# A change to a kernel

A Trainium2 kernel in raw Bass for eight cores. Each change is traced through the code before it is run; then its result is given, and at the end why.

## The inputs

From the reference program:

~~~python
kernel_name = 'mk_dlrm_tower_d1_rec_r8_b6b7fd'
~~~

The reference program's inputs, by name, type and shape, before any split over the cores:

~~~text
dense_ctx: float32 [1024, 16]
ids: int32 [1024, 32]
tbl_0: float32 [1250, 16]
tbl_1: float32 [1000, 16]
tbl_2: float32 [1250, 16]
tbl_3: float32 [12500, 16]
tbl_4: float32 [12500, 16]
tbl_5: float32 [1250, 16]
tbl_6: float32 [12500, 16]
tbl_7: float32 [125000, 16]
tbl_8: float32 [1000, 16]
tbl_9: float32 [12500, 16]
tbl_10: float32 [1000, 16]
tbl_11: float32 [1000, 16]
tbl_12: float32 [12500, 16]
tbl_13: float32 [12500, 16]
tbl_14: float32 [12500, 16]
tbl_15: float32 [1250, 16]
tbl_16: float32 [125000, 16]
tbl_17: float32 [125000, 16]
tbl_18: float32 [12500, 16]
tbl_19: float32 [125000, 16]
tbl_20: float32 [12500, 16]
tbl_21: float32 [1250, 16]
tbl_22: float32 [1250, 16]
tbl_23: float32 [1250, 16]
tbl_24: float32 [1000, 16]
tbl_25: float32 [12500, 16]
tbl_26: float32 [1250, 16]
tbl_27: float32 [12500, 16]
tbl_28: float32 [125000, 16]
tbl_29: float32 [125000, 16]
tbl_30: float32 [125000, 16]
tbl_31: float32 [1250, 16]
W_top1: float32 [272, 512]
b_top1: float32 [512]
W_top2: float32 [512, 256]
b_top2: float32 [256]
W_top3: float32 [256, 1]
L0_rec_W0: float32 [128, 1024]
L0_rec_b0: float32 [128]
L0_rec_W1: float32 [128, 2048]
L0_rec_b1: float32 [128]
L0_rec_W2: float32 [128, 2048]
L0_rec_b2: float32 [128]
~~~

## The kernel

This version passes the check below. Parts that the changes do not touch are left out, as marked.

~~~python
from contextlib import ExitStack
import concourse.bass as bass
from concourse import mybir
F32 = mybir.dt.float32
F32R = mybir.dt.float32r
I32 = mybir.dt.int32
ALU = mybir.AluOpType
ACT = mybir.ActivationFunctionType
AXIS = mybir.AxisListType
CORES = 8
FIELDS, EMB, P = 32, 16, 128
# ... lines 12 to 28 stand in the diff
INSIDE = {"1B": "0C", "1C": "0D", "1D": "0E"}
LAST = MAIN[-1]
# ... lines 31 to 84 stand in the diff
        def sb(name, shape, dt=F32):
            return ctx.enter_context(nc.sbuf_tensor(name, shape, dt))
        def ps(name, shape):
            return ctx.enter_context(nc.psum_tensor(name, shape, F32))
        def sem(name):
            return ctx.enter_context(nc.semaphore(name))
        NS, NN = len(SPLIT), len(NATIVE)
# ... lines 92 to 101 stand in the diff
        zlo = sb("zlo", [P, S_RING, 2 * WIDE], F32R)
        z16 = sb("z16", [96, WIDE])
        z16s = sb("z16s", [96, WIDE], F32R)
        w0 = sb("w0", [P, 4, P])
        w16 = sb("w16", [96, P])
        w16s = sb("w16s", [96, P], F32R)
        w_hi = sb("w_hi", [P, 2, 2 * NS, P], F32R)
        w_lo = sb("w_lo", [P, 2, 2 * NS, P], F32R)
        w_nat = sb("w_nat", [P, 2, 2 * NN, P])
        bias = sb("bias", [P, 3])
        kept = [sb(f"kept_{c}", [P, 2, WIDE]) for c in "ab"]
        zsum = sb("zsum", [P, 2, SAMPLES])
# ... lines 114 to 120 stand in the diff
        unused = xrep[1][:, :, :].rearrange("p t n -> p (t n)")
        warm = z_ring[:, Z_RING - 1, 0:P]
        w_stage = [unused[:, 0:stage].rearrange("p (t o) -> p t o", o=P),
                   xrep[0][:, 0:NS, WIDTH[0]:WIDTH[0] + 2 * P]]
# ... lines 125 to 163 stand in the diff
        top_in = sem("top_in")
        rows_made = sem("rows_made")
        rows_in = [sem(f"rows_in_{c}") for c in NAMES.lower()]
# ... lines 167 to 181 stand in the diff
        wlo_ready = sem("wlo_ready")
        z_ready = sem("z_ready")
# ... lines 184 to 186 left out
        pe_done = sem("pe_done")
# ... lines 188 to 196 left out
        a1_dve = sem("a1_dve")
        a2_act = sem("a2_act")
# ... lines 199 to 204 stand in the diff
            return z_ring[:, RING.index((step, i)) % Z_RING, 0:2 * WIDTH[chunk(step)]]
        def slot(step, i):
            return S_ITEMS.index((step, i)) % S_RING
        def hi_of(step, i):
            return zhi[:, slot(step, i), 0:2 * WIDTH[chunk(step)]]
        def lo_of(step, i):
            return zlo[:, slot(step, i), 0:2 * WIDTH[chunk(step)]]
        def before(items, item, n):
# ... lines 213 to 219 stand in the diff
        def low_slot_free(eng, step, i):
            old = before(S_ITEMS, (step, i), S_RING)
            if old:
                eng.wait_ge(pe_done, PE[old[0], f"L{old[1]}"])
        def as_staged(w, n):
            return w[:, n].rearrange("p (t k) o -> p t (k o)", k=2) if n else w[:, n]
        block = ctx.enter_context(nc.Block())
        @block.sync
        def _(sp):
# ... lines 229 to 312 stand in the diff
            sp.wait_ge(out_stored, 16)
        TOP_LOADS = 7
        @block.gpsimd
# ... lines 316 to 322 stand in the diff
                    ).then_inc(rows_in[q], 16)
            def low(step, i):
                pool.wait_ge(hi_ready, HI[step, i])
                low_slot_free(pool, step, i)
                nc.gpsimd.tensor_tensor(lo_of(step, i), z_pair_of(step, i),
                                        hi_of(step, i).bitcast(F32), ALU.subtract).then_inc(lo_pool_ready, 1)
            def sum_part(step):
                q, part = chunk(step), layer(step) - 1
# ... lines 331 to 333 left out
                width = WIDTH[q] // 2
                for n in range(3):
                    nc.gpsimd.tensor_tensor(v[:, 0:width], v[:, 0:width], v[:, width:2 * width],
# ... lines 337 to 343 stand in the diff
            GATHERS_AFTER = {"1A": (0, 8), "2A": (0, 0, 4)}
            SUM_AT = {"2A": "1A", "1B": "2A", "1C": "1B", "2B": "1C", "1D": "2B", "2C": "1D", "1E": "2C",
                      "2D": "1E", "2E": "2D"}
            pool.wait_ge(ids_in, 16)
            nc.gpsimd.tensor_tensor(
                rows[...], ids[:, 0, :], ids[:, 1, :], ALU.add).then_inc(rows_made, 1)
            pool.wait_ge(rows_made, 1)
# ... lines 351 to 357 stand in the diff
                        gathers += GATHERS_AFTER[step][k]
                    if i == RELU_AFTER and step in SUM_AT:
                        sum_part(SUM_AT[step])
            assert gathers == GATHERS
        @block.scalar
# ... lines 363 to 372 stand in the diff
                if old:
                    act.wait_ge(pe_done, PE[old[0], f"H{old[1]}"])
                    low_made(act, *old)
                copy(hi_of(step, i), z_pair_of(step, i)).then_inc(hi_ready, 1)
            def high16(step):
                act.wait_ge(z_ready, Z[step, "16"])
                if chunk(step):
                    act.wait_ge(pe_done, PE["0" + NAMES[chunk(step) - 1], "16"])
                w = WIDTH[chunk(step)]
                copy(z16s[:, 0:w], z16[:, 0:w]).then_inc(hi_ready, 1)
# ... lines 383 to 389 stand in the diff
                        act.wait_ge(sum_pool, SUM["2" + NAMES[c - 2]])
                    nc.scalar.activation(v[:, 1, :], yy[:, :], ACT.Relu,
                                         bias=bias[:, 2:3]).then_inc(y_read, 1)
                    return
                on, off = (up, down) if n == 0 else (down, up)
                to = h[c]
                if n == 0 and h_bank[c] in h_bank[:c]:
                    act.wait_ge(z_ready, Z["2" + NAMES[h_bank.index(h_bank[c])], Z_ORDER[-1]])
                nc.scalar.activation(to[on, :], yy[on, :], ACT.Relu, bias=bias[on, n:n + 1])
                nc.scalar.activation(to[off, :], yy[on, :], ACT.Relu,
                                     bias=bias[on, n:n + 1]).then_inc(h_ready, 1)
                if c >= 2 and n == 0:
# ... lines 402 to 443 stand in the diff
                nc.scalar.activation(a1[:, m, :], top1_bank[m][:, 0:SAMPLES], ACT.Relu,
                                     bias=tb1[:, m:m + 1]).then_inc(a1_act, 1)
            act.wait_ge(top2_done, 1)
            nc.scalar.activation(a2[:, 0, :], top2_bank[0][:, 0:SAMPLES], ACT.Relu,
                                 bias=tb2[:, 0:1]).then_inc(a2_act, 1)
        @block.vector
        def _(dve):
            def slot_free(step, i):
                old = before(RING, (step, i), Z_RING)
                if not old:
                    return
# ... lines 455 to 461 stand in the diff
            def z_pair(step, i):
                c, n = chunk(step), layer(step)
                if i == Z_ORDER[0]:
                    dve.wait_ge(h_ready, H[f"{n - 1}{step[1]}"])
                if n == 1:
                    dve.wait_ge(xrep_in[c % 2][i // 2], 32 * (c // 2 + 1))
                slot_free(step, i)
                nc.vector.tensor_tensor(
                    z_pair_of(step, i).rearrange("p (t n) -> p t n", t=2),
                    xrep[c % 2][:, 2 * i:2 * i + 2, 0:WIDTH[c]],
                    h[c][:, None, :].to_broadcast([P, 2, WIDTH[c]]), ALU.mult).then_inc(z_ready, 1)
            def low(step, i):
                dve.wait_ge(hi_ready, HI[step, i])
# ... lines 475 to 512 stand in the diff
            dve.wait_ge(w0_in, 3 * 16)
            nc.vector.tensor_tensor(w0[...], w0[...], w0m, ALU.add).then_inc(w0_ready, 1)
            dve.wait_ge(w16_in, 3 * 16)
            nc.vector.tensor_tensor(w16[...], w16[...], w16m, ALU.add).then_inc(w0_ready, 1)
            dve.wait_ge(whi_ready, 1)
            dve.wait_ge(w0_ready, 2)
# ... lines 519 to 555 stand in the diff
            for m in (1, 3):
                dve.wait_ge(top1_done, m + 1)
                nc.vector.tensor_scalar(a1[:, m, :], top1_bank[m][:, 0:SAMPLES], tb1[:, m:m + 1], 0.0,
                                        ALU.add, ALU.max).then_inc(a1_dve, 1)
            dve.wait_ge(top2_done, 2)
            nc.vector.tensor_scalar(a2[:, 1, :], top2_bank[1][:, 0:SAMPLES], tb2[:, 1:2], 0.0,
                                    ALU.add, ALU.max).then_inc(a2_dve, 1)
            dve.wait_ge(top3_done, 1)
# ... lines 564 to 598 stand in the diff
                    pe.wait_ge(y_read, Y[old])
            def layer0(step):
                y_free(step)
                yy, width = y_of(step), WIDTH[chunk(step)]
                for i in range(2):
                    pe.wait_ge(z_ready, Z[step, i])
                    for k in range(2):
                        op = nc.tensor.matmul(yy, w0[:, 2 * i + k, :],
                                              z_pair_of(step, i)[:, k * width:(k + 1) * width],
                                              start=(i == 0 and k == 0), stop=False)
                    op.then_inc(pe_done, 1)
                pe.wait_ge(lo_dve_ready, LO_DVE[step, "16"])
                nc.tensor.matmul(yy, w16s[:, :], z16s[:, 0:width], start=False, stop=True).then_inc(pe_done, 1)
# ... lines 612 to 618 stand in the diff
                    terms = [(w_nat[:, n, 2 * at + k, :], z_pair_of(step, i), k) for k in range(2)]
                else:
                    at = SPLIT.index(i)
                    if kind == "H":
                        pe.wait_ge(hi_ready, HI[step, i])
# ... lines 624 to 628 left out
                for t, (w, z, k) in enumerate(terms):
                    op = nc.tensor.matmul(y_of(step), w, z[:, k * width:(k + 1) * width],
                                          start=(first and t == 0),
                                          stop=(final and t == len(terms) - 1))
# ... lines 633 to 655 stand in the diff
                if step == "2A":
                    pe.wait_ge(native_in[1], 16)
                    pe.wait_ge(wlo_ready, 3)
# ... lines 659 to 665 stand in the diff
                        if m == 3:
# ... lines 667 to 680 stand in the diff
                nc.tensor.matmul(top1_bank[m][:, 0:SAMPLES], t1[:, 1, m * P:(m + 1) * P], zsum[:, 1, :],
# ... lines 682 to 700 left out
def kernel(**inputs):
# ... lines 702 to 708 left out
    w0 = a["L0_rec_W0"].reshape(P, FIELDS, FIELDS)
# ... lines 710 to 716 left out
    low = np.arange(16)
# ... lines 718 to 724 left out
    first = np.array([sum(sizes[:f]) for f in range(FIELDS)], np.int32)
# ... lines 726 to 729 left out
    first = laid_out(np.broadcast_to(first, (SAMPLES, FIELDS)))
    ids = [np.stack([laid_out(v), first], axis=1) for v in a["ids"].reshape(CORES, SAMPLES, FIELDS)]
    part = np.arange(P)
    takes = [part, part + 16] + [part + part // FIELDS + 4 * j for j in range(4)]
    select = np.zeros((FIELDS, SLOTS, P), np.float32)
    select[np.stack(takes) % FIELDS, np.arange(SLOTS)[:, None], part[None, :]] = 1
    shared = {
        "table": np.concatenate([a[f"tbl_{f}"] for f in range(FIELDS)]),
        "eye": np.concatenate([np.tile(np.eye(CHUNK_S[0], dtype=np.float32), (GROUPS[0], 1)),
                               np.repeat(np.eye(GROUPS[0], dtype=np.float32), CHUNK_S[0], axis=0)], axis=1),
        "ident": np.eye(P, dtype=np.float32), "select": select,
        "w0": tiles(w0[:, rows, near]), "w0m": tiles(mirror),
# ... lines 742 to 762 left out
~~~

## The check

Each version is built for the chip and then run in the instruction-level simulator with its race detector on. The run must end, and the outputs must be finite and agree with the reference within bounds. A version can fail by a data race, a semaphore race, a deadlock, NaN or inf, wrong values, a read of memory that it has not written, or a refusal by the build. The simulator fills memory that was never written with NaN and refuses most reads of bytes that still belong to an earlier tile.

## Change 1, to the kernel above

~~~diff
--- before.py
+++ after.py
@@ -12,17 +12,19 @@
 HALF = P // 2
 BATCH = 1024
 SAMPLES = BATCH // CORES
-CHUNK_S = (16, 32, 32, 32, 16)
+CHUNK_S = (4,) * (SAMPLES // 4)
 CHUNKS = len(CHUNK_S)
 START = [sum(CHUNK_S[:c]) for c in range(CHUNKS)]
-WIDTH = [s * EMB for s in CHUNK_S]
-WIDE = max(WIDTH)
 GROUPS = [P // s for s in CHUNK_S]
 PER_GROUP = [FIELDS // g for g in GROUPS]
-GATHER_AT = [sum(PER_GROUP[:c]) for c in range(CHUNKS + 1)]
-GATHERS = GATHER_AT[-1]
+QUAD = CHUNK_S[0]
+GATHERS = CHUNKS
 NAMES = "ABCDE"
-COPIES = P // FIELDS
+SPAN = (16, 32, 32, 32, 16)
+BEGIN = [sum(SPAN[:c]) for c in range(len(SPAN))]
+WIDTH = [s * EMB for s in SPAN]
+WIDE = max(WIDTH)
+GATHER_AT = [b // QUAD for b in BEGIN] + [GATHERS]
 PAIRS = FIELDS // 4
 DENSE, TOP1, TOP2 = 16, 512, 256
 MAIN = ("0A", "1A", "0B", "2A", "1B", "1C", "2B", "1D", "2C", "1E", "2D", "2E")
@@ -31,54 +33,79 @@
 STEPS = tuple(s for m in MAIN for s in (m, INSIDE.get(m)) if s)
 RELU_ORDER = tuple(s for m in MAIN for s in (INSIDE.get(m), m) if s)
 Z_ORDER = (2, 0, 1, 3, 4, 5, 6, 7)
-CUT = {"1B": 3, "1C": 5, "1D": 5}
-class Share:
-    def __init__(self, dve, pe, pool):
-        self.dve, self.pe, self.pool = dve.split(), pe.split(), pool
-        self.dve_lows = tuple(int(x[1:]) for x in self.dve if x[0] == "d")
-        self.split = tuple(i for i in Z_ORDER if i in self.dve_lows + pool)
-        self.native = tuple(i for i in Z_ORDER if i not in self.split)
-    def lows_until(self, i):
-        return sum(x[0] == "d" for x in self.dve[:self.dve.index(f"z{i}") + 2])
-FIRST = Share("z2 z0 z1 z3 d1 z4 z5 z6 d5 z7 d6", "N2 H0 H1 H3 L1 N4 H5 H6 L0 N7 L5 L3 L6", (0, 3))
-FIVE = Share("z2 z0 z1 z3 d1 z4 z5 z6 z7 d6", "N2 H0 H1 H3 L1 N4 L0 H5 H6 L3 N7 L6 L5", (0, 3, 5))
-SIX = Share("z2 z0 z1 z3 d1 z4 z5 z6 z7 d6", "H2 H0 H1 H3 L2 L1 N4 L0 H5 H6 N7 L3 L6 L5", (2, 0, 3, 5))
-SEVEN = Share("z2 z0 z1 z3 d1 z4 z5 z6 d4 z7 d6", "H2 H0 H1 H3 L2 L1 H4 L0 H5 H6 L4 N7 L3 L6 L5",
-              (2, 0, 3, 5))
-SIX_POOL = Share("z2 z0 z1 z3 d1 z4 z5 z6 z7", "H2 H0 H1 H3 L2 L1 N4 L0 H5 H6 N7 L3 L5 L6", (2, 0, 3, 5, 6))
-SHARE = {"1A": FIRST, "2A": FIVE, "1B": SIX, "1C": SIX_POOL, "2B": SIX, "1D": SIX_POOL, "2C": SIX,
-         "1E": FIVE, "2D": SIX, "2E": SEVEN}
-SPLIT = tuple(i for i in range(PAIRS) if any(i in s.split for s in SHARE.values()))
-NATIVE = tuple(i for i in range(PAIRS) if any(i in s.native for s in SHARE.values()))
+DVE_ORDER = {
+    "0A": "sA xA aA qA bA lA w1 sB",
+    "1A": "z2 z0 xB z1 z3 d1 z4 qB z5 z6 aB d5 z7 bB sC d6",
+    "0B": "lB w2",
+    "2A": "z2 z0 xC z1 z3 d1 z4 z5 qC z6 z7 d6",
+    "1B": "z2 aC z0 z1 bC z3 d1 z4 lC z5 z6 sD z7 d6",
+    "1C": "z2 xD z0 z1 qD z3 d1 aD z4 z5 bD z6 lD z7",
+    "2B": "z2 z0 z1 z3 d1 z4 z5 z6 sE z7 d6",
+    "1D": "z2 xE z0 z1 qE z3 d1 aE z4 z5 bE z6 lE z7",
+    "2C": "z2 z0 z1 z3 d1 z4 z5 z6 z7 d6",
+    "1E": "z2 z0 z1 z3 d1 z4 z5 z6 z7 d6",
+    "2D": "z2 z0 z1 z3 d1 z4 z5 z6 z7 d6",
+    "2E": "z2 z0 z1 z3 d1 z4 z5 z6 d4 z7 d6",
+}
+PE_ORDER = {
+    "0A": "eA fA gA tA",
+    "1A": "N2 H0 H1 eB H3 L1 N4 H5 fB H6 L0 N7 gB L5 L3 L6",
+    "0B": "tB",
+    "2A": "N2 H0 H1 eC H3 L1 N4 L0 H5 H6 fC L3 N7 L6 L5",
+    "1B": "H2 H0 gC H1 H3 L2 L1 N4 tC L0 H5 H6 N7 L3 L6 L5",
+    "1C": "H2 H0 eD H1 H3 fD L2 L1 N4 gD L0 H5 H6 tD N7 L3 L5 L6",
+    "2B": "H2 H0 H1 H3 L2 L1 N4 L0 H5 H6 N7 L3 L6 L5",
+    "1D": "H2 H0 eE H1 H3 fE L2 L1 N4 gE L0 H5 H6 tE N7 L3 L5 L6",
+    "2C": "H2 H0 H1 H3 L2 L1 N4 L0 H5 H6 N7 L3 L6 L5",
+    "1E": "N2 H0 H1 H3 L1 N4 L0 H5 H6 L3 N7 L6 L5",
+    "2D": "H2 H0 H1 H3 L2 L1 N4 L0 H5 H6 N7 L3 L6 L5",
+    "2E": "H2 H0 H1 H3 L2 L1 H4 L0 H5 H6 L4 N7 L3 L6 L5",
+}
+ACT_ORDER = {
+    "0A": "xA cA w1 tA r0A xB",
+    "1A": "h0 h1 cB h3 h5 h6 w2",
+    "0B": "tB r1A",
+    "2A": "r0B xC h0 h1 cC h3 h5 h6",
+    "1B": "h2 h0 h1 h3 r2A h5 tC h6 r0C xD",
+    "1C": "h2 h0 cD h1 h3 r1B h5 h6 tD r0D",
+    "2B": "h2 h0 h1 h3 r1C h5 h6 xE",
+    "1D": "h2 h0 cE h1 h3 r2B h5 h6 tE r0E",
+    "2C": "h2 h0 h1 h3 r1D h5 h6",
+    "1E": "h0 h1 h3 r2C h5 h6",
+    "2D": "h2 h0 h1 h3 r1E h5 h6",
+    "2E": "h2 h0 h1 h3 r2D h4 h5 h6 r2E",
+}
+POOL_ORDER = {"1A": (0, 3), "2A": (0, 3, 5), "1B": (2, 0, 3, 5), "1C": (2, 0, 3, 5, 6), "2B": (2, 0, 3, 5),
+              "1D": (2, 0, 3, 5, 6), "2C": (2, 0, 3, 5), "1E": (0, 3, 5), "2D": (2, 0, 3, 5), "2E": (2, 0, 3, 5)}
 RELU_AFTER = 3
 Z_RING, S_RING, Y_BANKS = 8, 5, 3
-WARM_GATHER, WARM_TURNED, WARM_SELECTED, WARM_FIRST, WARM_SECOND = 25, 4, 2, 6, 8
-TURN = {"0A": 1, "1A": 2, "2A": 3, "1C": 4}
-TURN_AFTER = {"1A": "L3", "2A": "H6", "1C": "H5"}
-X4, ROT16, ROT = 0, 1, 2
-SLOTS = 6
 def layer(step):
     return int(step[0])
 def chunk(step):
     return NAMES.index(step[1])
-def in_order(layer0, rest, cut):
-    items = []
-    for s in MAIN:
-        own = [(s, k) for k in (layer0 if layer(s) == 0 else rest(s))]
-        n = cut(s) if s in INSIDE else len(own)
-        items += own[:n] + [(INSIDE[s], k) for k in layer0 if s in INSIDE] + own[n:]
-    return items
-def tally(items):
-    return {item: n + 1 for n, item in enumerate(items)}
-RING = in_order((0, 1), lambda s: Z_ORDER, lambda s: Z_ORDER.index(CUT[s]) + 1)
-S_ITEMS = in_order((), lambda s: SHARE[s].split, lambda s: 0)
-Z = tally(in_order((0, "16", 1), lambda s: Z_ORDER, lambda s: Z_ORDER.index(CUT[s]) + 1))
-PE = tally(in_order((0, 1, "16"), lambda s: SHARE[s].pe, lambda s: SHARE[s].pe.index(f"H{CUT[s]}") + 1))
-HI = tally(in_order(("16",), lambda s: SHARE[s].split, lambda s: SHARE[s].split.index(CUT[s]) + 1))
-LO_DVE = tally(in_order(("16",), lambda s: SHARE[s].dve_lows, lambda s: SHARE[s].lows_until(CUT[s])))
-LO_POOL = tally(in_order((), lambda s: SHARE[s].pool, lambda s: 0))
+def pairs(order, kinds):
+    return [(s, int(word[1:])) if word[1:].isdigit() else ("0" + word[1:], kinds[word[0]])
+            for s in MAIN for word in order[s].split() if word[0] in kinds]
+def tally(named):
+    return {item: n + 1 for n, item in enumerate(named)}
+SPLIT_OF = {s: tuple(int(w[1:]) for w in ACT_ORDER[s].split() if w[0] == "h") for s in MAIN}
+NATIVE_OF = {s: tuple(i for i in Z_ORDER if i not in SPLIT_OF[s]) for s in MAIN if layer(s)}
+SPLIT = tuple(i for i in range(PAIRS) if any(i in SPLIT_OF[s] for s in MAIN))
+NATIVE = tuple(i for i in range(PAIRS) if any(i in NATIVE_OF[s] for s in MAIN if layer(s)))
+RING = pairs(DVE_ORDER, {"z": None, "a": 0, "b": 1})
+Z = tally(pairs(DVE_ORDER, {"z": None, "a": 0, "q": "16", "b": 1}))
+S_ITEMS = pairs(ACT_ORDER, {"h": None})
+HI = tally(pairs(ACT_ORDER, {"h": None, "t": "16"}))
+LO_DVE = tally(pairs(DVE_ORDER, {"d": None, "l": "16"}))
+LO_POOL = tally([(s, i) for s in MAIN if layer(s) for i in POOL_ORDER[s]])
+PE = tally([item for s in MAIN for word in PE_ORDER[s].split() if word[0] in "NHLt"
+            for item in ([("0" + word[1:], k) for k in (0, 1, "16")] if word[0] == "t" else [(s, word)])])
 H = tally([s for s in RELU_ORDER if layer(s) < 2])
 Y = tally(RELU_ORDER)
+WARM_GATHER, WARM_FIRST, WARM_SECOND = 40, 6, 8
+X4, ROT16, ROT = 0, 1, 2
+SLOTS = 6
+SELECTED = {"e": (X4, ROT16), "f": (ROT, ROT + 1), "g": (ROT + 2, ROT + 3)}
 def build(nc, ids_d, table_d, eye_d, ident_d, select_d, w0_d, w0m_d, w16_d, w16m_d, w_split_d, w_native_d, bias_d,
           dense_d, top_w1, top_b1, top_w2, top_b2, top_w3, out_d):
     with ExitStack() as ctx:
@@ -92,10 +119,12 @@
         ids = sb("ids", [P, 2, GATHERS], I32)
         rows = sb("rows", [P, GATHERS], I32)
         gathered = sb("gathered", [P, GATHERS, EMB])
-        eye = sb("eye", [P, CHUNK_S[0] + GROUPS[0]])
-        ident = sb("ident", [P, P])
-        xt = sb("xt", [P, CHUNKS, P])
-        x0 = sb("x0", [P, SLOTS, WIDE])
+        eye = sb("eye", [P, QUAD + FIELDS])
+        early = sb("early", [P, 2, WIDE])
+        rounded = sb("rounded", [P, 2 * WIDE + SLOTS * P], F32R)
+        t2 = sb("t2", [P, 4, TOP2])
+        td = sb("td", [DENSE, TOP1])
+        dense = sb("dense", [DENSE, SAMPLES])
         xrep = [sb(f"xrep_{c}", [P, FIELDS // 2, WIDE]) for c in "ab"]
         z_ring = sb("z_ring", [P, Z_RING, 2 * WIDE])
         zhi = sb("zhi", [P, S_RING, 2 * WIDE], F32R)
@@ -114,7 +143,7 @@
         t3 = sb("t3", [P, 2])
         tb1 = sb("tb1", [P, 4])
         tb2 = sb("tb2", [P, 2])
-        a1 = sb("a1", [P, 4, SAMPLES])
+        a1 = gathered[:, :, :].rearrange("p n e -> p (n e)").rearrange("p (k n) -> p k n", k=4)
         a2 = sb("a2", [P, 2, SAMPLES])
         y_out = sb("y_out", [1, SAMPLES])
         stage = 2 * NS * P
@@ -125,39 +154,37 @@
         w0m = unused[:, stage:stage + 4 * P].rearrange("p (j o) -> p j o", j=4)
         w16m = unused[0:96, stage + 4 * P:stage + 5 * P]
         n = stage + 5 * P
-        select_stage = unused[0:FIELDS, n:n + SLOTS * P].rearrange("p (s o) -> p s o", o=P)
-        n += SLOTS * P
-        x = unused[0:FIELDS, n:n + WIDTH[0]]
-        n += WIDTH[0]
-        spread = unused[:, n:n + EMB * FIELDS].rearrange("p (e f) -> p e f", f=FIELDS)
-        top = x0[:, :, :].rearrange("p s n -> p (s n)")
-        n1, n2 = 2 * TOP1, 2 * TOP1 + 4 * TOP2
-        t1 = top[:, 0:n1].rearrange("p (k n) -> p k n", k=2)
-        t2 = top[:, n1:n2].rearrange("p (k n) -> p k n", k=4)
-        td = top[0:DENSE, n2:n2 + TOP1]
-        dense = top[0:DENSE, n2 + TOP1:n2 + TOP1 + SAMPLES]
-        select = zhi[0:FIELDS, 0, 0:SLOTS * P].rearrange("p (s o) -> p s o", o=P)
-        x_hi, x_lo = zhi[0:FIELDS, 1, 0:WIDTH[0]], zlo[0:FIELDS, 1, 0:WIDTH[0]]
-        x_dram = [nc.dram_tensor(f"x_dram_{c}", [2 * FIELDS, WIDTH[c]], F32, kind="Internal").ap()
-                  for c in range(CHUNKS)]
+        select_stage = unused[:, n:n + SLOTS * P]
+        t1 = early[:, :, :]
+        x4, spread = early[:, 0, :], early[:, 1, :]
+        x_hi, x_lo = rounded[:, 0:WIDE], rounded[:, WIDE:2 * WIDE]
+        select = rounded[:, 2 * WIDE:2 * WIDE + SLOTS * P].rearrange("p (s o) -> p s o", o=P)
+        x_dram = [nc.dram_tensor(f"x_dram_{c}", [FIELDS, WIDTH[c]], F32, kind="Internal").ap()
+                  for c in range(len(SPAN))]
         y_all = ps("y", [P, Y_BANKS, WIDE])
         y = [y_all[:, n, :] for n in range(Y_BANKS)]
-        h_all = ps("h", [P, 4, WIDE])
+        h_all = ps("h", [P, 3, WIDE])
         h_bank = (0, 1, 2, 0, 1)
         h = [h_all[:, n, 0:w] for n, w in zip(h_bank, WIDTH)]
-        spare = h_all[:, 3, :]
-        turned = ps("turned", [P, WIDE])
-        selected_pair = [y_all[:, 1:3, 0:WIDTH[0]], h_all[:, 2:4, 0:WIDTH[0]]]
-        selected_slot = [bank[:, 0:WIDTH[0]] for bank in
-                         (h_all[:, 0, :], h_all[:, 1, :], y[1], y[2], h_all[:, 2, :], spare)]
+        picked = ps("picked", [P, 2, WIDE])
+        def bank_of(c, slot):
+            if c == 0:
+                bank = {X4: h_all[:, 1, :], ROT16: h_all[:, 2, :], ROT: picked[:, 0, :], ROT + 1: picked[:, 1, :],
+                        ROT + 2: y[1], ROT + 3: y[2]}[slot]
+            else:
+                bank = picked[:, slot % 2, :]
+            return bank[:, 0:WIDTH[c]]
+        def banks_of(c, i):
+            return (picked if c or i == 0 else y_all[:, 1:3, :])[:, :, 0:WIDTH[c]]
         def y_of(step):
             return y[STEPS.index(step) % Y_BANKS][:, 0:WIDTH[chunk(step)]]
-        top1_bank = [spare, turned[:, :], h[2], y_of("1E")]
+        top1_bank = [picked[:, 0, :], picked[:, 1, :], h[2], y_of("1E")]
         top2_bank = [h[4], h[3]]
         top3_bank = y_of("2D")
         ids_in = sem("ids_in")
         w0_in = sem("w0_in")
         w16_in = sem("w16_in")
+        select_in = sem("select_in")
         bias_in = sem("bias_in")
         split_in = [sem(f"split_in_{n}") for n in (1, 2)]
         native_in = [sem(f"native_in_{n}") for n in (1, 2)]
@@ -167,15 +194,11 @@
         warm_ready = sem("warm_ready")
         select_ready = sem("select_ready")
         spread_ready = sem("spread_ready")
-        turned_ready = sem("turned_ready")
-        x_ready = sem("x_ready")
         x_hi_ready = sem("x_hi_ready")
         x_lo_ready = sem("x_lo_ready")
         selected = sem("selected")
         x4_ready = sem("x4_ready")
-        xt_ready = sem("xt_ready")
         x_stored = sem("x_stored")
-        x0_in = sem("x0_in")
         xrep_in = [[sem(f"xrep_in_{c}{q}") for q in range(4)] for c in "ab"]
         w0_ready = sem("w0_ready")
         whi_ready = sem("whi_ready")
@@ -199,6 +222,8 @@
         a2_dve = sem("a2_dve")
         y_out_ready = sem("y_out_ready")
         out_stored = sem("out_stored")
+        def selection(c, slot):
+            return SLOTS * c + slot + 1
         SUMS = [(s, layer(s) - 1) for s in STEPS if layer(s) and s != LAST]
         SUM = {s: n + 1 for n, (s, _) in enumerate(SUMS)}
         def z_pair_of(step, i):
@@ -213,7 +238,7 @@
             at = items.index(item) - n
             return items[at] if at >= 0 else None
         def low_made(eng, step, i):
-            if i in SHARE[step].pool:
+            if i in POOL_ORDER[step]:
                 eng.wait_ge(lo_pool_ready, LO_POOL[step, i])
             else:
                 eng.wait_ge(lo_dve_ready, LO_DVE[step, i])
@@ -229,84 +254,53 @@
             sp.dma_start(ids[...], ids_d).then_inc(ids_in, 16)
             for to, src in ((eye[...], eye_d), (w0[...], w0_d), (w0m, w0m_d)):
                 sp.dma_start(to, src).then_inc(w0_in, 16)
-            for to, src in ((w16[...], w16_d), (w16m, w16m_d), (select_stage, select_d)):
+            sp.dma_start(select_stage, bass.AP(tensor=select_d.tensor, offset=0,
+                                               ap=[[SLOTS * P, FIELDS], [0, QUAD], [1, SLOTS * P]])
+                         ).then_inc(select_in, 16)
+            for to, src in ((w16[...], w16_d), (w16m, w16m_d)):
                 sp.dma_start(to, src).then_inc(w16_in, 16)
+            sp.wait_ge(rows_in[0], 16 * (GATHER_AT[1] - GATHER_AT[0]))
             sp.dma_start(w_stage[0], w_split_d[:, 0]).then_inc(split_in[0], 16)
-            for to, src in ((bias[...], bias_d), (ident[...], ident_d)):
-                sp.dma_start(to, src).then_inc(bias_in, 16)
-            sp.wait_ge(rows_in[0], 16 * PER_GROUP[0])
-            sp.dma_start(w_stage[1], w_split_d[:, 1].rearrange("p (t k) o -> p t (k o)", k=2)
-                         ).then_inc(split_in[1], 16)
-            def x_rows(q, row, steps):
-                return bass.AP(tensor=x_dram[q].tensor, offset=row * WIDTH[q],
-                               ap=[[step * WIDTH[q], n] for step, n in steps] + [[1, WIDTH[q]]])
+            sp.dma_start(bias[...], bias_d).then_inc(bias_in, 16)
             def replicate(q, n):
                 for j in range(2):
                     sp.dma_start(xrep[q % 2][HALF * j:HALF * (j + 1), 4 * n:4 * n + 4, 0:WIDTH[q]],
-                                 x_rows(q, 8 * n + j, [(0, HALF), (2, 4)])
+                                 bass.AP(tensor=x_dram[q].tensor, offset=(8 * n + j) * WIDTH[q],
+                                         ap=[[0, HALF], [2 * WIDTH[q], 4], [1, WIDTH[q]]])
                                  ).then_inc(xrep_in[q % 2][n], 16)
-            def fetch_first():
-                sp.wait_ge(x_ready, 1)
-                sp.dma_start(x_dram[0][0:FIELDS, :], x).then_inc(x_stored, 16)
-                sp.dma_start(w_nat[:, 0], w_native_d[:, 0]).then_inc(native_in[0], 16)
-                sp.wait_ge(x_stored, 16)
-                for n in (1, 0):
-                    replicate(0, n)
             def store(q):
-                sp.wait_ge(xt_ready, q)
-                for r in range(2):
-                    sp.dma_start(bass.AP(tensor=x_dram[q].tensor, offset=r * FIELDS * WIDTH[q],
-                                         ap=[[CHUNK_S[q], PER_GROUP[q] * EMB],
-                                             [PER_GROUP[q] * WIDTH[q], GROUPS[q]], [1, CHUNK_S[q]]]),
-                                 xt[0:PER_GROUP[q] * EMB, q, :].rearrange("p (j b) -> p j b", j=GROUPS[q])
-                                 ).then_inc(x_stored, 16)
-            def fetch_x0(q):
-                sp.wait_ge(z_ready, Z["0" + NAMES[q - 1], 1])
-                sp.wait_ge(x_stored, 16 + 32 * q)
-                for r in range(COPIES):
-                    part = slice(FIELDS * r, FIELDS * (r + 1))
-                    sp.dma_start(x0[part, X4:ROT, 0:WIDTH[q]], x_rows(q, 0, [(1, FIELDS), (16, 2)])
-                                 ).then_inc(x0_in, 16)
-                    sp.dma_start(x0[part, ROT:SLOTS, 0:WIDTH[q]], x_rows(q, r, [(1, FIELDS), (4, 4)])
-                                 ).then_inc(x0_in, 16)
+                sp.wait_ge(x4_ready, q + 1)
+                sp.dma_start(x_dram[q], x4[0:FIELDS, 0:WIDTH[q]]).then_inc(x_stored, 16)
             def fetch_xrep(q, quarters=(1, 0, 2, 3)):
+                sp.wait_ge(x_stored, 16 * (q + 1))
                 for n in quarters:
                     if q >= 2:
                         sp.wait_ge(z_ready, Z["2" + NAMES[q - 2], 2 * n + 1])
                     replicate(q, n)
-            fetch_first()
-            replicate(0, 2)
+            store(0)
+            sp.dma_start(w_nat[:, 0], w_native_d[:, 0]).then_inc(native_in[0], 16)
+            fetch_xrep(0)
+            sp.dma_start(w_stage[1], w_split_d[:, 1].rearrange("p (t k) o -> p t (k o)", k=2)
+                         ).then_inc(split_in[1], 16)
+            sp.dma_start(w_nat[:, 1], w_native_d[:, 1]).then_inc(native_in[1], 16)
             store(1)
-            replicate(0, 3)
-            fetch_x0(1)
-            sp.dma_start(w_nat[:, 1], w_native_d[:, 1]).then_inc(native_in[1], 16)
-            sp.wait_ge(turned_ready, 1)
-            sp.wait_ge(x_lo_ready, 1)
             sp.wait_ge(w0_ready, 2)
             sp.wait_ge(wlo_ready, 2)
             sp.wait_ge(select_ready, 1)
-            replicate(1, 1)
+            fetch_xrep(1)
             store(2)
-            replicate(1, 0)
-            fetch_x0(2)
-            for n in (2, 3):
-                replicate(1, n)
             sp.wait_ge(wlo_ready, 3)
-            store(3)
-            fetch_xrep(2, (1, 0, 2))
-            fetch_x0(3)
-            fetch_xrep(2, (3,))
-            store(4)
-            fetch_xrep(3, (1, 0))
-            fetch_x0(4)
-            fetch_xrep(3, (2, 3))
+            for q in range(2, len(SPAN)):
+                fetch_xrep(q)
+                if q + 1 < len(SPAN):
+                    store(q + 1)
             sp.wait_ge(z_ready, Z["0" + NAMES[-1], 1])
-            fetch_xrep(4)
+            sp.wait_ge(selected, selection(len(SPAN) - 1, SLOTS - 1))
             sp.dma_start(t1, top_w1[0:2 * P, :].rearrange("(k p) n -> p k n", p=P)
                          ).then_inc(top_in, 16)
-            sp.dma_start(td, top_w1[2 * P:2 * P + DENSE, :]).then_inc(top_in, 16)
-            sp.dma_start(t2, top_w2.rearrange("(k p) n -> p k n", p=P)).then_inc(top_in, 16)
-            for to, src in ((dense, dense_d), (t3[...], top_w3), (tb1[...], top_b1), (tb2[...], top_b2)):
+            sp.dma_start(td[...], top_w1[2 * P:2 * P + DENSE, :]).then_inc(top_in, 16)
+            sp.dma_start(t2[...], top_w2.rearrange("(k p) n -> p k n", p=P)).then_inc(top_in, 16)
+            for to, src in ((dense[...], dense_d), (t3[...], top_w3), (tb1[...], top_b1), (tb2[...], top_b2)):
                 sp.dma_start(to, src).then_inc(top_in, 16)
             sp.wait_ge(y_out_ready, 1)
             sp.dma_start(out_d.rearrange("n a -> a n"), y_out[...]).then_inc(out_stored, 16)
@@ -316,7 +310,7 @@
         def _(pool):
             def gather(first, last):
                 for n in range(first, last):
-                    q = max(c for c in range(CHUNKS) if GATHER_AT[c] <= n)
+                    q = max(c for c in range(len(SPAN)) if GATHER_AT[c] <= n)
                     nc.gpsimd.indirect_dma_start(
                         out=gathered[:, n, :], out_offset=None, in_=table_d,
                         in_offset=bass.IndirectOffsetOnAxis(ap=rows[:, n:n + 1], axis=0),
@@ -337,7 +331,7 @@
                                             ALU.add).then_inc(folded, 1)
                     pool.wait_ge(folded, n0 + n + 1)
                     width //= 2
-                nc.gpsimd.tensor_tensor(zsum[:, part, START[q]:START[q] + CHUNK_S[q]],
+                nc.gpsimd.tensor_tensor(zsum[:, part, BEGIN[q]:BEGIN[q] + SPAN[q]],
                                         v[:, 0:width], v[:, width:2 * width],
                                         ALU.add).then_inc(sum_pool, 1)
             GATHERS_FIRST = 20
@@ -351,7 +345,7 @@
             gather(0, GATHERS_FIRST)
             gathers = GATHERS_FIRST
             for step in MAIN:
-                for k, i in enumerate(SHARE[step].pool if layer(step) else ()):
+                for k, i in enumerate(POOL_ORDER[step] if layer(step) else ()):
                     low(step, i)
                     if step in GATHERS_AFTER:
                         gather(gathers, gathers + GATHERS_AFTER[step][k])
@@ -363,10 +357,21 @@
         def _(act):
             def copy(to, src):
                 return nc.scalar.activation(to, src, ACT.Copy)
-            def turn_out(q):
-                act.wait_ge(turned_ready, q + 1)
-                copy(xt[0:PER_GROUP[q] * EMB, q, :], turned[0:PER_GROUP[q] * EMB, 0:P]
-                     ).then_inc(xt_ready, 1)
+            def high_x(c):
+                w = WIDTH[c]
+                act.wait_ge(spread_ready, c + 1)
+                if c:
+                    act.wait_ge(selected, selection(c - 1, SLOTS - 1))
+                copy(x_hi[:, 0:w], spread[:, 0:w]).then_inc(x_hi_ready, 1)
+            def copy_x(c):
+                act.wait_ge(selected, selection(c, X4))
+                if c:
+                    act.wait_ge(z_ready, Z["0" + NAMES[c - 1], 1])
+                    act.wait_ge(x_stored, 16 * c)
+                copy(x4[:, 0:WIDTH[c]], bank_of(c, X4)).then_inc(x4_ready, 1)
+            def high_weights(n):
+                act.wait_ge(split_in[n], 16)
+                copy(as_staged(w_hi, n), w_stage[n]).then_inc(whi_ready, 1)
             def high(step, i):
                 act.wait_ge(z_ready, Z[step, i])
                 old = before(S_ITEMS, (step, i), S_RING)
@@ -383,7 +388,7 @@
             up, down = slice(HALF, P), slice(0, HALF)
             def relu(step):
                 n, c = layer(step), chunk(step)
-                act.wait_ge(pe_done, PE[step, SHARE[step].pe[-1] if n else "16"])
+                act.wait_ge(pe_done, PE[step, PE_ORDER[step].split()[-1] if n else "16"])
                 yy, v = y_of(step), kept[c % 2][:, :, 0:WIDTH[c]]
                 if n == 2:
                     if c >= 2:
@@ -402,42 +407,27 @@
                     act.wait_ge(sum_pool, SUM["1" + NAMES[c - 2]])
                 nc.scalar.activation(v[off, 0, :], yy[off, :], ACT.Relu,
                                      bias=bias[off, n:n + 1]).then_inc(y_read, 1)
-            act.wait_ge(w16_in, 48)
-            copy(select, select_stage).then_inc(select_ready, 1)
+            act.wait_ge(select_in, 16)
+            copy(rounded[:, 2 * WIDE:], select_stage).then_inc(select_ready, 1)
             act.wait_ge(w0_ready, 2)
             copy(w16s[...], w16[...]).then_inc(whi_ready, 1)
-            act.wait_ge(split_in[0], 16)
-            copy(as_staged(w_hi, 0), w_stage[0]).then_inc(whi_ready, 1)
-            act.wait_ge(turned_ready, 1)
-            copy(x, turned[0:FIELDS, 0:WIDTH[0]]).then_inc(x_ready, 1)
-            act.wait_ge(x_ready, 1)
-            copy(x_hi, x).then_inc(x_hi_ready, 1)
-            act.wait_ge(selected, X4 + 1)
-            copy(x0[:, X4, 0:WIDTH[0]], selected_slot[X4]).then_inc(x4_ready, 1)
-            act.wait_ge(bias_in, 32)
-            high16("0A")
-            act.wait_ge(split_in[1], 16)
-            copy(as_staged(w_hi, 1), w_stage[1]).then_inc(whi_ready, 1)
-            relu("0A")
-            turn_out(TURN["0A"])
-            for step, last in zip(MAIN[1:], MAIN):
-                if layer(step) == 0:
-                    if step in TURN:
-                        turn_out(TURN[step])
-                    high16(step)
-                    relu(last)
-                    continue
-                for i in SHARE[step].split:
-                    high(step, i)
-                    if i == RELU_AFTER and last != "0A":
-                        relu(last)
-                    if step in INSIDE and i == CUT[step]:
-                        high16(INSIDE[step])
-                if step in TURN:
-                    turn_out(TURN[step])
-                if step in INSIDE:
-                    relu(INSIDE[step])
-            relu(LAST)
+            for step in MAIN:
+                for word in ACT_ORDER[step].split():
+                    kind, of = word[0], word[1:]
+                    if kind == "h":
+                        high(step, int(of))
+                    elif kind == "r":
+                        if of == "0A":
+                            act.wait_ge(bias_in, 16)
+                        relu(of)
+                    elif kind == "x":
+                        high_x(NAMES.index(of))
+                    elif kind == "c":
+                        copy_x(NAMES.index(of))
+                    elif kind == "t":
+                        high16("0" + of)
+                    elif kind == "w":
+                        high_weights(int(of) - 1)
             act.wait_ge(top_in, 16 * TOP_LOADS)
             for m in (0, 2):
                 act.wait_ge(top1_done, m + 1)
@@ -455,7 +445,7 @@
                 s, n = old
                 if layer(s) == 0:
                     dve.wait_ge(pe_done, PE[s, n])
-                elif n in SHARE[s].native:
+                elif n in NATIVE_OF[s]:
                     dve.wait_ge(pe_done, PE[s, f"N{n}"])
                 else:
                     low_made(dve, s, n)
@@ -475,38 +465,47 @@
                 low_slot_free(dve, step, i)
                 nc.vector.tensor_tensor(lo_of(step, i), z_pair_of(step, i),
                                         hi_of(step, i).bitcast(F32), ALU.subtract).then_inc(lo_dve_ready, 1)
-            def layer0(step):
-                c = chunk(step)
+            def spread_x(c):
+                n = SPAN[c] // QUAD
+                dve.wait_ge(rows_in[c], 16 * n)
+                if c:
+                    dve.wait_ge(x_hi_ready, c)
+                nc.vector.tensor_tensor(
+                    spread[:, 0:WIDTH[c]].rearrange("p (e n b) -> p e n b", n=n, b=QUAD),
+                    gathered[:, GATHER_AT[c]:GATHER_AT[c + 1], :].rearrange("p n e -> p e n")[:, :, :, None]
+                    .to_broadcast([P, EMB, n, QUAD]),
+                    eye[:, None, None, 0:QUAD].to_broadcast([P, EMB, n, QUAD]), ALU.mult
+                ).then_inc(spread_ready, 1)
+            def low_x(c):
                 w = WIDTH[c]
-                x4 = x0[:, X4:X4 + 1, 0:w]
-                shifted16 = x0[0:96, ROT16, 0:w]
-                shifted = [x0[:, n:n + 2, 0:w] for n in (ROT, ROT + 2)]
+                dve.wait_ge(x_hi_ready, c + 1)
                 if c:
-                    dve.wait_ge(x0_in, 16 * 2 * COPIES * c)
-                else:
-                    shifted16, shifted = selected_slot[ROT16][0:96, :], selected_pair
-                    dve.wait_ge(x4_ready, 1)
-                def pair(i):
-                    if c == 0:
-                        dve.wait_ge(selected, 3 * i + 3)
-                    slot_free(step, i)
-                    nc.vector.tensor_tensor(
-                        z_pair_of(step, i).rearrange("p (t n) -> p t n", t=2), shifted[i],
-                        x4.to_broadcast([P, 2, w]), ALU.mult).then_inc(z_ready, 1)
-                pair(0)
-                if c == 0:
-                    dve.wait_ge(selected, 4)
-                else:
+                    dve.wait_ge(selected, selection(c - 1, SLOTS - 1))
+                nc.vector.tensor_tensor(x_lo[:, 0:w], spread[:, 0:w], x_hi[:, 0:w].bitcast(F32),
+                                        ALU.subtract).then_inc(x_lo_ready, 1)
+            def pair0(c, i):
+                step, w = "0" + NAMES[c], WIDTH[c]
+                dve.wait_ge(x4_ready, c + 1)
+                dve.wait_ge(selected, selection(c, ROT + 2 * i + 1))
+                slot_free(step, i)
+                nc.vector.tensor_tensor(
+                    z_pair_of(step, i).rearrange("p (t n) -> p t n", t=2), banks_of(c, i),
+                    x4[:, None, 0:w].to_broadcast([P, 2, w]), ALU.mult).then_inc(z_ready, 1)
+            def short0(c):
+                w = WIDTH[c]
+                dve.wait_ge(x4_ready, c + 1)
+                dve.wait_ge(selected, selection(c, ROT16))
+                if c:
                     dve.wait_ge(lo_dve_ready, LO_DVE["0" + NAMES[c - 1], "16"])
-                nc.vector.tensor_tensor(z16[:, 0:w], shifted16, x0[0:96, X4, 0:w], ALU.mult
+                nc.vector.tensor_tensor(z16[:, 0:w], bank_of(c, ROT16)[0:96, :], x4[0:96, 0:w], ALU.mult
                                         ).then_inc(z_ready, 1)
-                pair(1)
             def low16(step):
                 dve.wait_ge(hi_ready, HI[step, "16"])
                 mid, w = slice(FIELDS, HALF), WIDTH[chunk(step)]
                 nc.vector.tensor_tensor(z16s[mid, 0:w], z16[mid, 0:w], z16s[mid, 0:w].bitcast(F32),
                                         ALU.subtract).then_inc(lo_dve_ready, 1)
             def w_low(n):
+                dve.wait_ge(whi_ready, n + 2)
                 nc.vector.tensor_tensor(as_staged(w_lo, n), w_stage[n], as_staged(w_hi, n).bitcast(F32),
                                         ALU.subtract).then_inc(wlo_ready, 1)
             nc.vector.memset(warm, 0.0).then_inc(warm_ready, 1)
@@ -519,37 +518,30 @@
             third = slice(HALF, 96)
             nc.vector.tensor_tensor(w16s[third, :], w16[third, :], w16s[third, :].bitcast(F32),
                                     ALU.subtract).then_inc(wlo_ready, 1)
-            dve.wait_ge(rows_in[0], 16 * PER_GROUP[0])
-            j, k = GROUPS[0], PER_GROUP[0]
-            nc.vector.tensor_tensor(
-                spread.rearrange("p e (j k) -> p e j k", j=j),
-                gathered[:, 0:k, :].rearrange("p k e -> p e k")[:, :, None, :].to_broadcast([P, EMB, j, k]),
-                eye[:, None, CHUNK_S[0]:, None].to_broadcast([P, EMB, j, k]), ALU.mult
-            ).then_inc(spread_ready, 1)
-            dve.wait_ge(x_hi_ready, 1)
-            nc.vector.tensor_tensor(x_lo, x, x_hi.bitcast(F32), ALU.subtract).then_inc(x_lo_ready, 1)
-            layer0("0A")
-            low16("0A")
-            dve.wait_ge(whi_ready, 2)
-            w_low(0)
-            for step in MAIN[1:]:
-                if layer(step) == 0:
-                    if step == "0B":
-                        dve.wait_ge(whi_ready, 3)
-                        w_low(1)
-                    layer0(step)
-                    low16(step)
-                    continue
-                for item, earlier in zip(SHARE[step].dve, (None,) + tuple(SHARE[step].dve)):
-                    (z_pair if item[0] == "z" else low)(step, int(item[1:]))
-                    if step in INSIDE:
-                        if item == f"z{CUT[step]}":
-                            layer0(INSIDE[step])
-                        if earlier == f"z{CUT[step]}":
-                            low16(INSIDE[step])
+            for step in MAIN:
+                for word in DVE_ORDER[step].split():
+                    kind, of = word[0], word[1:]
+                    if kind == "z":
+                        z_pair(step, int(of))
+                    elif kind == "d":
+                        low(step, int(of))
+                    elif kind == "s":
+                        spread_x(NAMES.index(of))
+                    elif kind == "x":
+                        low_x(NAMES.index(of))
+                    elif kind == "a":
+                        pair0(NAMES.index(of), 0)
+                    elif kind == "q":
+                        short0(NAMES.index(of))
+                    elif kind == "b":
+                        pair0(NAMES.index(of), 1)
+                    elif kind == "l":
+                        low16("0" + of)
+                    elif kind == "w":
+                        w_low(int(of) - 1)
             dve.wait_ge(y_read, Y[LAST])
-            q = CHUNKS - 1
-            nc.vector.tensor_reduce(zsum[:, 1, START[q]:START[q] + CHUNK_S[q]],
+            q = len(SPAN) - 1
+            nc.vector.tensor_reduce(zsum[:, 1, BEGIN[q]:BEGIN[q] + SPAN[q]],
                                     kept[q % 2][:, 1, 0:WIDTH[q]].rearrange("p (e b) -> p b e", e=EMB),
                                     AXIS.X, ALU.add).then_inc(sum_dve, 1)
             dve.wait_ge(top_in, 16 * TOP_LOADS)
@@ -564,35 +556,25 @@
             nc.vector.tensor_copy(y_out[...], top3_bank[0:1, 0:SAMPLES]).then_inc(y_out_ready, 1)
         @block.tensor
         def _(pe):
-            def turn_first():
-                pe.wait_ge(spread_ready, 1)
-                for e in range(EMB):
-                    op = nc.tensor.matmul(turned[0:FIELDS, e * CHUNK_S[0]:(e + 1) * CHUNK_S[0]],
-                                          spread[:, e, :], eye[:, 0:CHUNK_S[0]], start=True, stop=True)
-                op.then_inc(turned_ready, 1)
-            def select_x():
-                pe.wait_ge(x_hi_ready, 1)
-                for slots in (X4, ROT, ROT + 1), (ROT16, ROT + 2, ROT + 3):
-                    for n in slots:
-                        nc.tensor.matmul(selected_slot[n], select[:, n, :], x_hi,
-                                         start=True, stop=False)
-                    pe.wait_ge(x_lo_ready, 1)
-                    for n in slots:
-                        nc.tensor.matmul(selected_slot[n], select[:, n, :], x_lo,
-                                         start=False, stop=True).then_inc(selected, 1)
+            def select_x(c, kind):
+                w = WIDTH[c]
+                pe.wait_ge(x_hi_ready, c + 1)
+                if c and kind == "e":
+                    pe.wait_ge(z_ready, Z["0" + NAMES[c - 1], 1])
+                elif c and kind == "f":
+                    pe.wait_ge(x4_ready, c + 1)
+                    pe.wait_ge(z_ready, Z["0" + NAMES[c], "16"])
+                elif c:
+                    pe.wait_ge(z_ready, Z["0" + NAMES[c], 0])
+                for n in SELECTED[kind]:
+                    nc.tensor.matmul(bank_of(c, n), select[:, n, :], x_hi[:, 0:w], start=True, stop=False)
+                pe.wait_ge(x_lo_ready, c + 1)
+                for n in SELECTED[kind]:
+                    nc.tensor.matmul(bank_of(c, n), select[:, n, :], x_lo[:, 0:w], start=False, stop=True
+                                     ).then_inc(selected, 1)
             def keep_warm(n, bank=y[0], operand=warm):
                 for _ in range(n):
                     nc.tensor.matmul(bank[:, 0:P], operand, operand, start=True, stop=True)
-            def turn(q):
-                if q > 1:
-                    pe.wait_ge(xt_ready, q - 1)
-                else:
-                    pe.wait_ge(x_ready, 1)
-                pe.wait_ge(rows_in[q], 16 * PER_GROUP[q])
-                nc.tensor.matmul(turned[0:PER_GROUP[q] * EMB, 0:P],
-                                 gathered[:, GATHER_AT[q]:GATHER_AT[q + 1], :].rearrange("p k e -> p (k e)"),
-                                 ident[:, :], start=True, stop=True, is_transpose=True
-                                 ).then_inc(turned_ready, 1)
             def y_free(step):
                 old = before(STEPS, step, Y_BANKS)
                 if old:
@@ -612,7 +594,8 @@
             def item_of(step, item):
                 kind, i = item[0], int(item[1:])
                 n, width = layer(step) - 1, WIDTH[chunk(step)]
-                first, final = item == SHARE[step].pe[0], item == SHARE[step].pe[-1]
+                own = [x for x in PE_ORDER[step].split() if x[0] in "NHL"]
+                first, final = item == own[0], item == own[-1]
                 if kind == "N":
                     pe.wait_ge(z_ready, Z[step, i])
                     at = NATIVE.index(i)
@@ -633,23 +616,18 @@
                 op.then_inc(pe_done, 1)
             pe.wait_ge(warm_ready, 1)
             keep_warm(WARM_GATHER)
-            pe.wait_ge(w0_in, 3 * 16)
-            turn_first()
             pe.wait_ge(select_ready, 1)
-            keep_warm(WARM_TURNED)
-            select_x()
-            keep_warm(WARM_SELECTED)
+            for kind in "efg":
+                select_x(0, kind)
             pe.wait_ge(w0_ready, 2)
             pe.wait_ge(wlo_ready, 1)
             layer0("0A")
-            pe.wait_ge(bias_in, 32)
-            keep_warm(WARM_FIRST, y[1], ident[:, :])
-            turn(TURN["0A"])
+            keep_warm(WARM_FIRST, y[1], w0[:, 0, :])
             pe.wait_ge(native_in[0], 16)
             pe.wait_ge(wlo_ready, 2)
             for step in MAIN[1:]:
                 if layer(step) == 0:
-                    keep_warm(WARM_SECOND, y_of(step), ident[:, :])
+                    keep_warm(WARM_SECOND, y_of(step), w0[:, 0, :])
                     layer0(step)
                     continue
                 y_free(step)
@@ -659,7 +637,7 @@
                 if step == LAST:
                     pe.wait_ge(top_in, 16 * TOP_LOADS)
                     pe.wait_ge(sum_pool, SUM["1E"])
-                    pe.wait_ge(xt_ready, CHUNKS - 1)
+                    pe.wait_ge(z_ready, Z["0" + NAMES[-1], 1])
                     pe.wait_ge(z_ready, Z["2C", Z_ORDER[-1]])
                     for m in range(4):
                         out = slice(m * P, (m + 1) * P)
@@ -667,14 +645,15 @@
                             pe.wait_ge(y_read, Y["1E"])
                         nc.tensor.matmul(top1_bank[m][:, 0:SAMPLES], t1[:, 0, out], zsum[:, 0, :],
                                          start=True, stop=False)
-                        nc.tensor.matmul(top1_bank[m][:, 0:SAMPLES], td[:, out], dense,
+                        nc.tensor.matmul(top1_bank[m][:, 0:SAMPLES], td[:, out], dense[...],
                                          start=False, stop=False)
-                for item in SHARE[step].pe:
-                    item_of(step, item)
-                    if step in TURN and item == TURN_AFTER[step]:
-                        turn(TURN[step])
-                    if step in INSIDE and item == f"H{CUT[step]}":
-                        layer0(INSIDE[step])
+                for word in PE_ORDER[step].split():
+                    if word[0] in "efg":
+                        select_x(NAMES.index(word[1:]), word[0])
+                    elif word[0] == "t":
+                        layer0("0" + word[1:])
+                    else:
+                        item_of(step, word)
             pe.wait_ge(sum_pool, SUM["2D"])
             pe.wait_ge(sum_dve, 1)
             for m in range(4):
~~~

### Trace

1. The diff, hunk by hunk.
   - Constants: `CHUNK_S` becomes 32 chunks of 4, `SPAN` holds the old spans, and `GATHER_AT` is [0, 4, 12, 20, 28, 32].
   - Order tables: `Share` and `CUT` give way to word strings for DVE, PE and ACT and to tuples for Pool; `RING`, `Z`, `HI`, `LO_*` and `PE` are rebuilt from them.
   - Buffers: `ident`, `xt`, `x0` go; `early`, `rounded`, `t2`, `td`, `dense` come; `a1` becomes a view of `gathered`.
   - PSUM: `h_all` shrinks to 3 banks, and `turned` becomes `picked` with 2.
   - Semaphores: `select_in` is added; the turn, `xt` and `x0` semaphores go.
   - SP: the select load moves to `select_in`, and `w16_in` keeps two loads; the x store and replication are reordered.
   - ACT, DVE and PE: loops driven by words, plus new `spread_x`, `low_x`, `pair0`, `short0`, `high_x`, `copy_x`, `high_weights` and a rewritten `select_x`; Pool's loop now reads `POOL_ORDER`.

2. Space. Does the new set fit? NS = 7 (pairs 0 to 6) and NN = 3 (2, 4, 7). Bytes per partition:
   - `xrep` 65536, `z_ring` 32768, `zhi` and `zlo` 40960, `z16` and `z16s` 4096: 143360.
   - `w0` 2048, `w16` and `w16s` 1024, `w_hi` and `w_lo` 28672, `w_nat` 6144, `kept` 8192, `zsum` 1024: 190464 so far.
   - `early` 4096, `rounded` 7168, `t2` 4096, `td` 2048, `dense` 512: 208384.
   - `gathered` 2048, `ids` 256, `rows` 128, `eye` 144, `bias` 12, `t3`, `tb1` and `tb2` 32, `a2` 1024, `y_out` 512: 212540.
   
   The Trainium skill's SBUF page leaves about 208 KiB (212992) after the descriptor scratch. The slack is a few hundred bytes, and rounding the small tensors to 32 bytes costs about 100. It fits, narrowly. PSUM is 3 + 3 + 2 = 8 banks of 2 KiB, which is exact.

3. Layout. `eye` is 4 + 32 = 36 columns on both sides. `spread_x` for chunk 0 has n = 4, so it waits for `rows_in[0]` at 64, and gathers 0 to 3 raise it to 64. Its output is 16·4·4 = 256 = `WIDTH[0]`. The middle span has n = 8 and 512 columns. The last has gathers 28 to 31 and 256 columns. `select_stage` at `unused[:, 2432:3200]` lies inside the 8192 columns. The select source is [32, 4, 768] with a zero step against a [128, 768] destination; both have 98304 elements. Whether the builder wants equal ranks is not visible here.

4. Banks. For c ≥ 1 `picked` is reused by e, f, g. Is a read still open when f writes? f waits `x4_ready` at c + 1 and `Z["0" + NAMES[c], "16"]`; g waits Z[.., 0]; the next e waits Z[.., 1]. Each covers the readers of both banks. For c = 0 the six slots have six different banks, and y[1] and y[2] are rewritten by `keep_warm` only after `layer0("0A")` has waited for Z["0A", 1]. This closes.

5. `early` and `rounded`. `copy_x(c)` waits for Z of the previous span's pair 1 and for `x_stored` at 16·c, so the DVE and DMA readers of `x4` are done. `high_x(c)` waits for the last selection of c − 1, and `spread_x(c)` for `x_hi_ready` at c. `low_x(c - 1)` finished earlier, because PE waited on `x_lo_ready` before the selections that DVE has since awaited. `t1` overwrites `early` after Z["0E", 1] and the last selection. No fault appears.

6. Startup semaphores. Is each threshold still reachable?
   - `w0_in`: the loop `((eye[...], eye_d), (w0[...], w0_d), (w0m, w0m_d))` gives 3·16 = 48. DVE runs `dve.wait_ge(w0_in, 3 * 16)`. Met.
   - `select_in`: one DMA, 16. ACT runs `act.wait_ge(select_in, 16)`. Met.
   - `bias_in`: one load now, 16. ACT waits for 16, and PE's old wait for 32 is deleted. Met.
   - `w16_in`: the loop is now `for to, src in ((w16[...], w16_d), (w16m, w16m_d)):`, two DMAs of 16, so the final value is 32. ACT's `act.wait_ge(w16_in, 48)` is removed. DVE's wait is in the unchanged block between two hunks: `dve.wait_ge(w16_in, 3 * 16)`, which is 48.

7. Is the DVE line really kept, and can anything else raise `w16_in`? The DVE hunk ending at old line 512 and the next one starting at 519 leave lines 513 to 518 untouched. Those are printed, with `dve.wait_ge(w16_in, 3 * 16)` among them. The SP hunk spans old lines 229 to 312, the whole load sequence, and its only `w16_in` increments are the two above. The omitted lines lie in semaphore declarations, the folding code, matmul operand selection and the end of PE's top layers. No printed line elsewhere loads `w16`. The value stops at 32 and the wait never passes.

8. What stands behind it. DVE has run the memset and the first `w0` add, so `w0_ready` is 1. The `w16` add that would raise it to 2 sits after the blocked wait.
   - ACT copies `select`, then blocks at `act.wait_ge(w0_ready, 2)`, before `xA`.
   - DVE never reaches `sA`, so `spread_ready` stays 0.
   - PE runs `keep_warm(40)`, passes `select_ready`, and blocks in `select_x(0, "e")` at `pe.wait_ge(x_hi_ready, 1)`.
   - SP loads `w_stage[0]` and `bias`, then blocks in `store(0)` at `sp.wait_ge(x4_ready, 1)`.
   - Pool issues its first 20 gathers, then needs `hi_ready` for 1A.
   
   All five queues stop, and no in-flight DMA raises `w16_in` further.

9. Remaining places. Z, HI, LO and PE counts come from the same words and tuples that drive the engines, for instance a, q, b as (0, "16", 1), and `layer0` gives three `pe_done` increments as tallied. `a1` over `gathered` is 32·16 = 4·128 columns, written only after top1, long after `sE`. These add no earlier fault.

10. Weighing. The missing third increment of `w16_in` stops every schedule in the startup code, before any x product exists. The accesses that run before the stop are loads, a memset, warm matmuls on cleared bytes, one add and a copy, all ordered by waits. The tight space and the rank of the select source are only possible build refusals. The forecast is a hang: DVE waits for 48 on a semaphore that ends at 32.

Verdict before the run: it deadlocks (chance of passing: 2 in 100).

### Result

The version deadlocked.

~~~text
DeadlockException: Deadlock detected!
simulate(): machine quiescent with 37 timeline(s) still parked — deadlock:
  core 0 I-1203: parked on SemWait { wait: SyncWait { sync_type: semaphore, id: 119, ant_name: Some("x_hi_ready"), wait_mode: sem_ge_imm, wait_value: Some(1), wait_reg: None }, receive_overhead_ns: 29 }
  core 0 I-214: parked on SemWait { wait: SyncWait { sync_type: semaphore, id: 136, ant_name: Some("hi_ready"), wait_mode: sem_ge_imm, wait_value: Some(2), wait_reg: None }, receive_overhead_ns: 35 }
  core 0 I-438: parked on SemWait { wait: SyncWait { sync_type: semaphore, id: 132, ant_name: Some("w0_ready"), wait_mode: sem_ge_imm, wait_va
~~~

## Trying a fix

Steps 6 to 8 found this: `x_hi_ready` at 1, `hi_ready` at 2 and `w0_ready` all park behind DVE's 48 on `w16_in`; the message is cut. Behind it, 1B cycles too: `lC` awaits `tC`, ACT's `h5` precedes `tC`, and `h5` awaits `z5`, after `lC`.

~~~diff
--- before.py
+++ after.py
@@ -39,5 +39,5 @@
     "0B": "lB w2",
     "2A": "z2 z0 xC z1 z3 d1 z4 z5 qC z6 z7 d6",
-    "1B": "z2 aC z0 z1 bC z3 d1 z4 lC z5 z6 sD z7 d6",
+    "1B": "z2 aC z0 z1 bC z3 d1 z4 z5 lC z6 sD z7 d6",
     "1C": "z2 xD z0 z1 qD z3 d1 aD z4 z5 bD z6 lD z7",
     "2B": "z2 z0 z1 z3 d1 z4 z5 z6 sE z7 d6",
@@ -512,5 +512,5 @@
             dve.wait_ge(w0_in, 3 * 16)
             nc.vector.tensor_tensor(w0[...], w0[...], w0m, ALU.add).then_inc(w0_ready, 1)
-            dve.wait_ge(w16_in, 3 * 16)
+            dve.wait_ge(w16_in, 2 * 16)
             nc.vector.tensor_tensor(w16[...], w16[...], w16m, ALU.add).then_inc(w0_ready, 1)
             dve.wait_ge(whi_ready, 1)
~~~

DVE now waits for 32, exactly what the two loads give, so both additions run and `w0_ready` reaches 2. In 1B, `z5` frees `h5`, then `tC`, then `lC`, then PE's `tC`. The exchange changes no tally: `Z` holds no `l` word and `LO_DVE` holds no `z` word. The risk is a further race or cycle in code that never ran; recounting the other steps' words showed none. Chance of passing: 82 in 100.

The patched version passed the check.

The run confirms that both hunks together end with right values and no race; the patched version was not run on a chip. The patch cures both faults and keeps all of the change. It gives up only the place of `lC` ahead of `z5`, an order that could never run: ACT's `h5` stands before `tC`, so `lC`, and with it PE's `tC`, already needed that product. No run tested either hunk alone, so the 1B cycle rests on the word lists.

## Why change 1 failed

The rule comes from the code: a wait passes only if the increments reach its threshold. Before the change, `(select_stage, select_d)` was the third load on `w16_in` and made up the 48.

The second fault has its own rule: each engine runs its words in order, so a wait must not need, directly or through other engines, a word that stands behind it. The old loops placed `high16` and the multiplies around one `CUT`; in the new lists nothing ties the two orders together. In "1C" and "1D", `z6` already precedes `lD` and `lE`.

A chip would hang too (not run): no instruction supplies the missing 16, and the Trainium skill's hang page lists unsatisfiable semaphore waits as a cause.

The trace in hindsight. The forecast was right, and steps 6 to 8 decided it. One detail is false: step 10 counts "one add"; two run, since Pool also adds `ids` into `rows`. Step 9's "add no earlier fault" holds, but it compared counts only, not word order, and missed the "1B" cycle, which the patched version removes. The space sum of 212540 bytes recounts exactly. The message comes from simulation, so the build accepted the space and the select source, and the patched version keeps both. Step 7 set the left-out lines aside by their place, and its list of those places misses the ones in the host function `kernel`; its conclusion stands, since the diff's full hunk of loads supports it.

To carry over. When a load moves to another semaphore, recount every wait on both the old and the new one, including waits between hunks. When word lists replace the loops that ordered the engines, check all the lists together, with the waits between them, for cycles, as well as the counts; a cycle may run through more than two engines.
